# A change to a kernel

A Trainium2 kernel in raw Bass. Each change is traced through the code before it is run; then its result is given, and at the end why.

## The reference

~~~python
import numpy as np
import jax
import jax.numpy as jnp
def _softmax(x, axis=-1):
    return jax.nn.softmax(x, axis=axis)
def _gelu(x):
    return jax.nn.gelu(x, approximate=True)
def _silu(x):
    return jax.nn.silu(x)
def _sigmoid(x):
    return jax.nn.sigmoid(x)
def _layernorm(x, axis=-1, eps=1e-05):
    m = jnp.mean(x, axis=axis, keepdims=True)
    v = jnp.var(x, axis=axis, keepdims=True)
    return (x - m) / jnp.sqrt(v + eps)
def _scatter_add(tgt, idx, src, axis=0):
    return tgt.at[idx].add(src)
def _segment_sum(src, seg, n):
    return jax.ops.segment_sum(src, seg, n)
kernel_name = 'mk_seq_preln_d1_jaxref_r4_e9ffb5'
def setup_inputs(seed: int=0):
    np.random.seed(seed)
    _w = jnp.asarray
    def _L0_attn_setup():
        import jax, jax.numpy as jnp
        import numpy as np
        EMBED_DIM = 256
        NUM_HEADS = 16
        HEAD_DIM = EMBED_DIM // NUM_HEADS
        NUM_DECAYS = 2
        BATCH = 2
        SEQ = 512
        W_SCALE = 0.02
        key = jax.random.key(seed)
        ks = jax.random.split(key, 12)
        d = EMBED_DIM
        inp = {'x': jax.random.normal(ks[0], (BATCH, SEQ, d), dtype=jnp.float32), 'Wq': jax.random.normal(ks[1], (d, d), dtype=jnp.float32) * W_SCALE, 'bq': jnp.zeros((d,), dtype=jnp.float32), 'Wk': jax.random.normal(ks[2], (d, d), dtype=jnp.float32) * W_SCALE, 'bk': jnp.zeros((d,), dtype=jnp.float32), 'Wv': jax.random.normal(ks[3], (d, d), dtype=jnp.float32) * W_SCALE, 'bv': jnp.zeros((d,), dtype=jnp.float32), 'Wo': jax.random.normal(ks[4], (d, d), dtype=jnp.float32) * W_SCALE, 'bo': jnp.zeros((d,), dtype=jnp.float32), 'decay_params': jax.random.uniform(ks[5], (NUM_HEADS, NUM_DECAYS), dtype=jnp.float32), 'mix_weights': jax.random.normal(ks[6], (NUM_HEADS, NUM_DECAYS), dtype=jnp.float32)}
        return inp
    _L0_attn_in = _L0_attn_setup()
    def _L0_ffn_setup():
        import jax, jax.numpy as jnp
        import numpy as np
        EPS = 1e-05
        def _quantize(W):
            gamma = jnp.mean(jnp.abs(W))
            return jnp.clip(jnp.round(W / (gamma + EPS)), -1.0, 1.0)
        key = jax.random.key(seed)
        k_x, k_w1, k_b1, k_w2, k_b2 = jax.random.split(key, 5)
        n_embd = 256
        d_ff = 4 * n_embd
        B, S = (4, 1024)
        bound1 = 1.0 / np.sqrt(n_embd)
        bound2 = 1.0 / np.sqrt(d_ff)
        x = jax.random.normal(k_x, (B, S, n_embd), dtype=jnp.float32)
        W1 = jax.random.uniform(k_w1, (d_ff, n_embd), jnp.float32, -bound1, bound1)
        b1 = jax.random.uniform(k_b1, (d_ff,), jnp.float32, -bound1, bound1)
        W2 = jax.random.uniform(k_w2, (n_embd, d_ff), jnp.float32, -bound2, bound2)
        b2 = jax.random.uniform(k_b2, (n_embd,), jnp.float32, -bound2, bound2)
        return {'x': x, 'W1': W1, 'b1': b1, 'W2': W2, 'b2': b2}
    _L0_ffn_in = _L0_ffn_setup()
    _d = {'L0_attn_x': _L0_attn_in['x'], 'L0_attn_Wq': _L0_attn_in['Wq'], 'L0_attn_bq': _L0_attn_in['bq'], 'L0_attn_Wk': _L0_attn_in['Wk'], 'L0_attn_bk': _L0_attn_in['bk'], 'L0_attn_Wv': _L0_attn_in['Wv'], 'L0_attn_bv': _L0_attn_in['bv'], 'L0_attn_Wo': _L0_attn_in['Wo'], 'L0_attn_bo': _L0_attn_in['bo'], 'L0_attn_decay_params': _L0_attn_in['decay_params'], 'L0_attn_mix_weights': _L0_attn_in['mix_weights'], 'L0_ffn_W1': _L0_ffn_in['W1'], 'L0_ffn_b1': _L0_ffn_in['b1'], 'L0_ffn_W2': _L0_ffn_in['W2'], 'L0_ffn_b2': _L0_ffn_in['b2']}
    _x0 = _d['L0_attn_x']
    _d['L0_attn_x'] = jax.random.normal(jax.random.fold_in(jax.random.key(seed), 1), (2, 2048, 256), dtype=_x0.dtype)
    del _x0
    return _d
def reference(L0_attn_x, L0_attn_Wq, L0_attn_bq, L0_attn_Wk, L0_attn_bk, L0_attn_Wv, L0_attn_bv, L0_attn_Wo, L0_attn_bo, L0_attn_decay_params, L0_attn_mix_weights, L0_ffn_W1, L0_ffn_b1, L0_ffn_W2, L0_ffn_b2):
    def _L0_attn_ref(x, Wq, bq, Wk, bk, Wv, bv, Wo, bo, decay_params, mix_weights):
        import jax, jax.numpy as jnp
        import numpy as np
        EMBED_DIM = 256
        NUM_HEADS = 16
        HEAD_DIM = EMBED_DIM // NUM_HEADS
        NUM_DECAYS = 2
        BATCH = 2
        SEQ = 512
        W_SCALE = 0.02
        B, S, _ = x.shape
        H, D = (NUM_HEADS, HEAD_DIM)
        def proj(W, b):
            return (jnp.einsum('bse,fe->bsf', x, W) + b).reshape(B, S, H, D).transpose(0, 2, 1, 3)
        q = proj(Wq, bq)
        k = proj(Wk, bk)
        v = proj(Wv, bv)
        attn_scores = jnp.einsum('bhqd,bhkd->bhqk', q, k) / jnp.sqrt(jnp.float32(D))
        t = jnp.arange(S, dtype=jnp.float32)
        time_diffs = jnp.abs(t[:, None] - t[None, :])
        dp = jnp.clip(decay_params, 0.01, 0.9999)
        decay_masks = dp[:, :, None, None] ** time_diffs[None, None, :, :]
        mix = jax.nn.softmax(mix_weights, axis=-1)
        decay_mask = jnp.einsum('hnqk,hn->hqk', decay_masks, mix)
        attn_scores = attn_scores * decay_mask[None]
        attn_probs = jax.nn.softmax(attn_scores, axis=-1)
        out = jnp.einsum('bhqk,bhkd->bhqd', attn_probs, v)
        out = out.transpose(0, 2, 1, 3).reshape(B, S, H * D)
        return jnp.einsum('bse,fe->bsf', out, Wo) + bo
    def _L0_ffn_ref(x, W1, b1, W2, b2):
        import jax, jax.numpy as jnp
        import numpy as np
        EPS = 1e-05
        def _quantize(W):
            gamma = jnp.mean(jnp.abs(W))
            return jnp.clip(jnp.round(W / (gamma + EPS)), -1.0, 1.0)
        Wq1 = _quantize(W1)
        Wq2 = _quantize(W2)
        h = jax.nn.relu(jnp.einsum('bsd,fd->bsf', x, Wq1) + b1)
        out = jnp.einsum('bsf,df->bsd', h, Wq2) + b2
        return out
    x = L0_attn_x
    x = x + _L0_attn_ref(_layernorm(x, axis=-1), L0_attn_Wq, L0_attn_bq, L0_attn_Wk, L0_attn_bk, L0_attn_Wv, L0_attn_bv, L0_attn_Wo, L0_attn_bo, L0_attn_decay_params, L0_attn_mix_weights)
    x = x + _L0_ffn_ref(_layernorm(x, axis=-1), L0_ffn_W1, L0_ffn_b1, L0_ffn_W2, L0_ffn_b2)
    return x
_drawn_inputs = setup_inputs
def setup_inputs(seed=0):
    import zlib
    import numpy as np
    out = dict(_drawn_inputs(seed))
    spreads = {'L0_attn_bq': (0.0, 0.8),
     'L0_attn_bk': (0.0, 0.8),
     'L0_attn_bv': (0.0, 0.281),
     'L0_attn_bo': (0.0, 0.1)}
    factors = {'L0_attn_Wq': 8.0,
     'L0_attn_Wk': 8.0,
     'L0_attn_Wv': 8.0,
     'L0_attn_decay_params': 8.0,
     'L0_attn_mix_weights': 8.0,
     'L0_ffn_b1': 22.387,
     'L0_ffn_b2': 64.0}
    for name, (base, spread) in spreads.items():
        noise = np.random.default_rng([zlib.crc32(name.encode()), seed]).standard_normal(out[name].shape)
        drawn = base * np.exp(spread * noise) if base else spread * noise
        out[name] = jnp.asarray(drawn.astype(out[name].dtype))
    for name, factor in factors.items():
        out[name] = (out[name] * factor).astype(out[name].dtype)
    return out
~~~

## The kernel

This version passes the check below. Parts that the changes do not touch are left out, as marked.

~~~python
from contextlib import ExitStack
import concourse.bass as bass
from concourse import mybir
F32 = mybir.dt.float32
F16 = mybir.dt.float16
ALU = mybir.AluOpType
ACT = mybir.ActivationFunctionType
AX = mybir.AxisListType
P = 128
BATCH, SEQ, EMBED = 2, 2048, 256
HEADS, HEAD_DIM, DECAYS = 16, 16, 2
FF = 4 * EMBED
EC = EMBED // P
FC = FF // P
BLOCKS = SEQ // P
PAIRS = HEADS // 2
STEPS = BATCH * PAIRS
GROUP = 512
TILES = GROUP // P
GROUPS = BATCH * SEQ // GROUP
HALF = SEQ // 2
LEVELS = (1024, 512, 256, 128)
RAW = len(LEVELS)
ROWS = DECAYS * HEAD_DIM
SIDES = 2 * HEADS
# ... lines 26 to 31 stand in the diff
LN_EPS = 1e-5
Q_EPS = 1e-5
QUADS = 16
# ... lines 35 to 37 left out
def spread_hat(eng, scr, first, last):
    row = scr["hat_row"][first:last]
    return eng.dma_start(scr["hat"][first:last].rearrange("h p x -> p h x"),
                         row.unsqueeze(0).broadcast_to([P, last - first, 2 * P]))
class PairBuilder:
# ... lines 43 to 45 left out
        self.hi = sb("hi", [P, RAW + 1, SEQ], F16)
        self.lo = sb("lo", [P, RAW + 1, SEQ], F16)
# ... lines 48 to 64 left out
    def load_tables(self, sp, pair, done):
        half = P // 2
        tables = self.scr["table"].rearrange("(k h s) n x -> k h s n x", k=2, s=2)
        for k in range(2):
            for s in range(2):
                first = k * half + s * ROWS
# ... lines 71 to 77 left out
    def load_part(self, sp, stack, h, k, done, level, count, first, columns):
        row = (2 * k + h) * ROWS
        hi, lo = self.hi, self.lo
        for j, part in enumerate((hi, lo, hi) if k else (hi, hi, lo)):
# ... lines 82 to 98 left out
    def factors(self, level, side):
        hs = LEVELS[level]
        part = self.table[:, 2 * HALF - hs:2 * HALF] if side == 0 else self.table[:, 0:hs]
# ... lines 102 to 124 left out
    def multiply(self, ops, c):
        level, side = self.at(c)
        ops.tensor_tensor(self.source(c), self.half_view(self.qk[:], level, side),
                          self.factors(level, side), ALU.mult).then_inc(self.decayed_ready, 1)
    def cast(self, act, c, builds):
# ... lines 130 to 132 left out
        self.nc.scalar.copy(self.half_view(self.hi[:, level], level, side), self.source(c)).then_inc(self.hi_ready, 1)
    def rest(self, eng, ops, c, builds, casts=None):
        level, side = self.at(c)
        eng.wait_ge(self.hi_ready, self.CHUNKS * builds + (c + 1 if casts is None else casts))
# ... lines 137 to 143 stand in the diff
            return ctx.enter_context(nc.sbuf_tensor(name, shape, dt))
        def sem(name):
            return ctx.enter_context(nc.semaphore(name))
        wn = sb("wn", [P, 4, EC, EMBED])
        wo_turned = sb("wo_turned", [P, EC, EMBED])
        w_hi = sb("w_hi", [P, 3, EC, EMBED], F16)
        w_lo = sb("w_lo", [P, 3, EC, EMBED], F16)
        bv_all = sb("bv_all", [P, EMBED])
# ... lines 152 to 174 left out
        turn = ctx.enter_context(nc.psum_tensor("turn", [P, EC, GROUP], F32))
        v_bank = ctx.enter_context(nc.psum_tensor("v_bank", [P, 2, 512], F32))
        qk_bank = ctx.enter_context(nc.psum_tensor("qk_bank", [P, 4, GROUP], F32))
# ... lines 178 to 180 left out
        w_turned, w_taken, w_lo_ready = sem("w_turned"), sem("w_taken"), sem("w_lo_ready")
# ... lines 182 to 186 left out
        rows_in = [sem(f"first_rows{g}") for g in range(4)]
# ... lines 188 to 259 left out
        def _(pool):
# ... lines 261 to 279 left out
            while n < HALF // 2:
                ins = nc.gpsimd.tensor_tensor(power[:, :, n + 1:2 * n + 1], power[:, :, 1:1 + n],
                                              power[:, :, n:n + 1].broadcast_to([SIDES, DECAYS, n]), ALU.mult)
                down = power[:, :, 2 * HALF - n:2 * HALF]
                ins = nc.gpsimd.tensor_tensor(power[:, :, 2 * HALF - 2 * n:2 * HALF - n], down,
# ... lines 285 to 302 left out
            for at, n, first in sides:
                nc.gpsimd.tensor_tensor(hat_part[:, at:at + n], power[0:HEADS, 0, first:first + n],
                                        mix_hat[:, 0:1].broadcast_to([HEADS, n]), ALU.mult)
                ins = nc.gpsimd.tensor_tensor(hat[:, at:at + n], power[0:HEADS, 1, first:first + n],
# ... lines 307 to 313 left out
        def _(dve):
            steps = [0]
            def first(ins):
# ... lines 317 to 324 left out
            def measure(g):
# ... lines 326 to 335 left out
                nc.vector.tensor_scalar(rstd[:, u], mv[:, u, :, 1], LN_EPS, None, ALU.add).then_inc(sqrt_in, 1)
            def invert(g):
# ... lines 338 to 340 left out
                nc.vector.scalar_tensor_tensor(out=shift[:, u], in0=mv[:, u, :, 0], scalar=-1.0, in1=rstd[:, u],
                                               op0=ALU.mult, op1=ALU.mult).then_inc(shift_ready, 1)
            def x_t_of(g):
                dve.wait_ge(xt_act, g + 1)
# ... lines 345 to 352 stand in the diff
                if g >= 2:
                    dve.wait_ge(stored[u], STORES * QUADS * (g // 2))
                for h in range(2):
                    dve.wait_ge(v_done, 2 * g + h + 1)
                    nc.vector.tensor_tensor(v_out[:, u, 2 * h:2 * h + 2], v_bank[:, h].rearrange("p (t e) -> p t e", t=2),
                                            lead(bv_all[:], 2), ALU.add).then_inc(v_taken, 1)
            def product(c):
                if c == 2:
                    dve.wait_ge(tables_in, 4 * QUADS)
                    for g in (0, 1):
                        dve.wait_ge(rows_in[g], 2 * QUADS)
                if c == 3:
                    for g in (2, 3):
                        dve.wait_ge(rows_in[g], 2 * QUADS)
# ... lines 367 to 375 left out
            first(nc.vector.tensor_reduce(mix_hm[:], mix_h[:], AX.X, ALU.max))
            nc.vector.tensor_scalar(mix_h[:], mix_h[:], mix_hm[:, 0:1], None, ALU.subtract).then_inc(mix_diff, 1)
            measure(1)
            w_rest(0, 2)
            dve.wait_ge(bias_in, 3 * QUADS)
            nc.vector.tensor_scalar(kbias[:], k_bias_in[:], SCALE, None, ALU.mult)
            nc.vector.tensor_scalar(qbias[:], q_bias_in[:], SCALE, None, ALU.mult).then_inc(bias_ready, 1)
            first(nc.vector.tensor_scalar(bv_all[:], bv_all[:], W_SCALE, None, ALU.mult))
            x_t_of(0)
# ... lines 385 to 390 stand in the diff
            first(nc.vector.tensor_scalar(mix_h[:], mix_h[:], mix_hm[:, 0:1], None, ALU.mult))
            first(nc.vector.tensor_scalar(mix_hat[:], mix_h[0:HEADS], 0.5, None, ALU.mult))
            nc.vector.memset(mix_h[0:HEADS], 1.0).then_inc(mix_ready, 1)
            def body(g, between=(), behind=()):
# ... lines 395 to 397 left out
                if g + 1 < GROUPS:
# ... lines 399 to 413 left out
        def _(act):
# ... lines 415 to 420 left out
            act.dma_start(bv_all[:], bass.AP(a["bv"].tensor, 0, [[0, P], [1, EMBED]])).then_inc(bias_in, QUADS)
# ... lines 422 to 426 left out
            def normal(g):
                u = g % 2
                act.wait_ge(shift_ready, g + 1)
                for t in range(TILES):
                    tile = x[:, g % XBUFS, t]
                    ins = nc.scalar.activation(tile, tile, ACT.Identity, bias=shift[:, u, t:t + 1],
                                               scale=rstd[:, u, t:t + 1])
                ins.then_inc(hat_done, 1)
            def x_t_of(g):
                act.wait_ge(turned, g + 1)
                if g >= 2:
                    act.wait_ge(qk_done, 4 * (g - 1))
# ... lines 439 to 449 stand in the diff
                if k == 0 and g >= 2:
                    act.wait_ge(stored[u], STORES * QUADS * (g // 2))
                    if g - 2 < HALF_GROUPS:
                        act.wait_ge(rows_in[g - 2], 2 * QUADS)
                for m in range(2):
                    act.wait_ge(qk_done, 4 * g + 2 * k + m + 1)
                    nc.scalar.activation(out[:, u, m], qk_bank[:, 2 * k + m], ACT.Identity, bias=bias[:, m:m + 1],
                                         scale=SCALE / W_SCALE).then_inc(taken, 1)
            def cast(c):
                if c == 0:
                    for g in (0, 1):
                        act.wait_ge(rows_in[g], 2 * QUADS)
                if c == 1:
                    for g in (2, 3):
                        act.wait_ge(rows_in[g], 2 * QUADS)
# ... lines 465 to 502 left out
        def _(pe):
            def turn_x(g):
# ... lines 505 to 507 left out
                for c in range(EC):
                    for t in range(TILES):
                        last = nc.tensor.transpose(turn[:, c, t * P:(t + 1) * P], x[:, g % XBUFS, t, c * P:(c + 1) * P], ident[:])
                last.then_inc(turned, 1)
            def turn_w(m):
                pe.wait_ge(w_in[m], QUADS)
                for ec in range(EC):
                    for fc in range(EC):
                        src = wo_turned if m == 3 else wn[:, m]
                        last = nc.tensor.transpose(qk_bank[:, m, (ec * EC + fc) * P:(ec * EC + fc + 1) * P],
                                                   src[:, fc, ec * P:(ec + 1) * P], ident[:])
                last.then_inc(w_turned, 1)
            def body(g):
                u = g % 2
                pe.wait_ge(xt_dve, g + 1)
                if g == 0:
                    pe.wait_ge(w_lo_ready, 1)
                if g >= 1:
                    pe.wait_ge(v_taken, 2 * g)
                parts = [(c, x_part, w_part) for c in range(EC)
                         for x_part, w_part in ((xt_hi, w_hi), (xt_lo, w_hi), (xt_hi, w_lo))]
                for t in range(TILES):
                    for j, (c, x_part, w_part) in enumerate(parts):
                        last = nc.tensor.matmul(v_bank[:, t // 2, (t % 2) * EMBED:(t % 2 + 1) * EMBED],
                                                x_part[:, u, c, t * P:(t + 1) * P], w_part[:, 2, c],
                                                start=(j == 0), stop=(j == len(parts) - 1), skip_group_check=True)
                    if t % 2:
                        last.then_inc(v_done, 1)
                if g + 1 < GROUPS:
# ... lines 537 to 543 stand in the diff
                    if k == 2 and g >= 1:
                        pe.wait_ge(q_taken, 2 * g)
                    for j, (c, x_part, w_part) in enumerate(parts):
                        last = nc.tensor.matmul(qk_bank[:, k], w_part[:, w, c, m * P:(m + 1) * P], x_part[:, u, c],
                                                start=(j == 0), stop=(j == len(parts) - 1))
                    last.then_inc(qk_done, 1)
# ... lines 550 to 558 left out
SLOTS = BLOCKS * 2
UNIT_SLOTS = BLOCKS // 2
UNITS = 4
LEAD = UNIT_SLOTS + 4
RING = 3
# ... lines 564 to 567 left out
EXPS = 2 * SLOTS
# ... lines 569 to 583 left out
def score_parts(block, side):
    at = block * P
    parts = []
    for level, hs in enumerate(LEVELS):
        mate = (at // hs) ^ 1
        for col in range(mate * hs, (mate + 1) * hs, min(hs, 512)):
            parts.append((level, col, min(hs, 512)))
# ... lines 591 to 597 stand in the diff
        def sb(name, shape, dt=F32):
            return ctx.enter_context(nc.sbuf_tensor(name, shape, dt))
        def sem(name):
            return ctx.enter_context(nc.semaphore(name))
        q_stack = [builder.q_stack, sb("q_stack1", [STACK + MAXROWS, 2, RAW + 1, HALF], F16)]
        k_stack = [builder.k_stack, sb("k_stack1", [STACK + MAXROWS, RAW + 1, SEQ], F16)]
        probs = sb("probs", [P, 4, HALF])
        diag = [sb(f"diag{h}", [P, BLOCKS, P]) for h in range(2)]
        mask = [sb(f"mask{h}", [P, P]) for h in range(2)]
        v_ones = [sb(f"v_ones{h}", [P, BLOCKS, ROWS]) for h in range(2)]
# ... lines 608 to 617 left out
        heads_out = sb("heads_out", [P, 2, 512])
        tile = [ctx.enter_context(nc.psum_tensor(f"tile{t}", [P, 2, 512], F32)) for t in range(2)]
        ring = ctx.enter_context(nc.psum_tensor("ring", [P, RING + 1, 512], F32))
# ... lines 621 to 626 stand in the diff
        z = sb("z", [P, TILES, EMBED])
        z_hi = sb("z_hi", [P, EC, GROUP], F16)
        z_lo = sb("z_lo", [P, EC, GROUP], F16)
        hidden = probs[:].rearrange("p b (f x) -> p (b f) x", x=GROUP)
        h_hi = diag[1][:].rearrange("p b x -> p (b x)").bitcast(F16).rearrange("p (f x) -> p f x", f=FC)
        h_lo = builder.qk[:].bitcast(F16).rearrange("p (f x) -> p f x", f=FC)
# ... lines 633 to 643 left out
        attn = ring[:, 0:2].rearrange("p b (t e) -> p (b t) e", e=EMBED)
# ... lines 645 to 649 left out
        exp_done = sem("exp_done")
        probs_used = sem("probs_used")
        ring_full = sem("ring_full")
        ring_free = sem("ring_free")
        acc_full, acc_free = sem("acc_full"), sem("acc_free")
# ... lines 655 to 658 left out
        rows_in = sem("rows_in")
        diag_ready = sem("diag_ready")
# ... lines 661 to 666 left out
        v_in = [sem(f"v_in{h}") for h in range(2)]
# ... lines 668 to 673 left out
        w_turned, w_taken = sem("ffn_w_turned"), sem("ffn_w_taken")
# ... lines 675 to 681 left out
            return ring[:, (TOTAL_BANK + q) % RING]
        sums_loaded = [sem(f"sums_loaded{u}") for u in range(2)]
# ... lines 684 to 689 stand in the diff
        z_hi_ready, z_lo_ready = sem("z_hi_ready"), sem("z_lo_ready")
        up_done, up_taken, h_lo_ready = sem("up_done"), sem("up_taken"), sem("h_lo_ready")
# ... lines 692 to 715 left out
        def _(sp):
# ... lines 717 to 866 left out
            for g in range(GROUPS):
# ... lines 868 to 879 left out
                if g == 1:
# ... lines 881 to 884 left out
                    sp.wait_ge(rows_in, QUADS * UNITS * STEPS)
            store_result(GROUPS - 1)
            for u in range(2):
                sp.wait_ge(stored[u], GROUPS // 2 * QUADS)
        @block.gpsimd
        def _(pool):
# ... lines 891 to 894 left out
            def diag_minus_max(h, half, count):
                pool.wait_ge(max_ready, count)
                part = diag[h][:, half * UNIT_SLOTS:(half + 1) * UNIT_SLOTS]
                nc.gpsimd.tensor_tensor(part, part, row_max[:, half].unsqueeze(2).broadcast_to([P, UNIT_SLOTS, P]),
                                        ALU.subtract).then_inc(diag_ready, 1)
            def add_out_bias(g):
                pool.wait_ge(x_loaded[g % 2], QUADS * (g // 2 + 1))
                nc.gpsimd.tensor_tensor(x_in[:, g % 2], x_in[:, g % 2], lead(keep["bo_all"][:], TILES), ALU.add
                                        ).then_inc(x_bias_ready, 1)
            def divide(g):
                u = g % 2
                pool.wait_ge(sums_loaded[u], 2 * EC * QUADS * (g // 2 + 1))
                nc.gpsimd.tensor_tensor(heads[u], sums_in[u][:, :, 0], sums_in[u][:, :, 1], ALU.add
                                        ).then_inc(sums_added, 1)
# ... lines 909 to 914 stand in the diff
                    steps[0] += 1
                    ins.then_inc(b2_step, 1)
                    pool.wait_ge(b2_step, steps[0])
                b2_all = keep["b2_all"]
                nc.gpsimd.memset(pick[:], 0.0)
                nc.gpsimd.memset(b2_rows[:], 0.0)
                then(nc.gpsimd.tensor_copy(b2_part[:, 0], b2_all[:]))
                then(nc.gpsimd.tensor_tensor(b2_rest[:], b2_all[:], b2_part[:, 0], ALU.subtract))
# ... lines 923 to 930 left out
            pool.sem_inc(diag_ready, 1)
            diag_minus_max(0, 0, 1)
            def step(i, o, more):
                for u in range(1, UNITS + 1 if more else UNITS):
# ... lines 935 to 940 left out
                    diag_minus_max((u // 2) % 2, u % 2, UNITS * i + u + 1)
                    if not more and u == 1:
# ... lines 943 to 951 stand in the diff
            def cast(c, builds):
                if c == 0:
# ... lines 954 to 963 left out
                act.wait_ge(sqrt_in, g + 1)
                nc.scalar.activation(rstd[:], rstd[:], ACT.Sqrt).then_inc(sqrt_out, 1)
# ... lines 966 to 971 stand in the diff
                nc.scalar.activation(h_hi[:, f], up(f), ACT.Relu, bias=bias)
                nc.scalar.activation(hidden[:, f], up(f), ACT.Relu, bias=bias).then_inc(up_taken, 1)
            act.sem_inc(acc_free, 1)
# ... lines 975 to 977 left out
            for h in range(2):
                rows = k_stack[h][STACK:STACK + MAXROWS, 0:RAW].rearrange("p l x -> p (l x)")
                nc.scalar.copy(rows, unit[STACK:STACK + MAXROWS].broadcast_to([MAXROWS, RAW * SEQ])
# ... lines 981 to 987 left out
            act.sem_inc(exp_done, 2)
            def step(i, o, more):
                def take_unit(u):
                    act.wait_ge(acc_full, UNITS * i + u + 1)
                    act.wait_ge(out_stored[u % 2], QUADS * (2 * i + u // 2 + 1))
                    nc.scalar.copy(heads_out[:, u % 2], acc[:]).then_inc(acc_free, 1)
                for s in range(SLOTS):
                    act.wait_ge(probs_used, SLOTS * o + s + 1)
                    for t in (2 * s, 2 * s + 1):
# ... lines 997 to 999 left out
                        act.wait_ge(tile_full, EXPS * o + t + 1)
                        nc.scalar.activation(probs[:, t % 4], tile[t % 2][:].rearrange("p a b -> p (a b)"), ACT.Exp,
                                             scale=1.0 / (SCALE * SCALE * HEAD_DIM ** 0.5)).then_inc(exp_done, 1)
# ... lines 1003 to 1011 left out
                if o == STEPS - 1:
                    take_unit(UNITS - 1)
            for_steps(step)
            for g in range(GROUPS):
                for f in range(FC):
# ... lines 1017 to 1022 stand in the diff
        def _(dve):
            def ring_bank(n):
                return ring[:, n % RING]
            def max_block(slot, b, i, o=0):
                h, q = b // BLOCKS % 2, b % BLOCKS
                out = part_max[:, b // UNIT_SLOTS % 2, b % UNIT_SLOTS]
                for k in range(ITEMS):
                    n = ring_item(slot, k)
                    if q == 0 and k == ITEMS - 1:
                        dve.wait_ge(mask_in[h], QUADS * (i + 1 + b // SLOTS))
# ... lines 1033 to 1038 left out
                    nc.vector.tensor_tensor_reduce(out=diag[h][:, q], in0=ring_bank(n)[:, 3 * P:4 * P], in1=mask[h][:],
                                                   scale=1.0, scalar=-3.0e38, op0=ALU.mult, op1=ALU.max,
                                                   accum_out=out[:, 4:5]).then_inc(ring_free, 1)
            def finish_max(par, seen, count):
                dve.wait_ge(blocks_seen, seen)
                if count is not None:
                    dve.wait_ge(diag_ready, count)
                nc.vector.tensor_reduce(row_max[:, par], part_max[:, par], AX.X, ALU.max).then_inc(max_ready, 1)
            def split_max(slot, unit_count, more=True, o=0):
                n = turn_item(slot, more)
                dve.wait_ge(ring_full, RING_STEP * o + n + AHEAD_ITEMS + 1)
                if unit_count is not None:
                    dve.wait_ge(rows_in, QUADS * unit_count)
                src = ring_bank(n)[0:MAXROWS * LO_ROWS, 0:P]
                nc.vector.tensor_scalar(max_rows[:], src, -1.0 / MAXUNIT, None, ALU.mult).then_inc(max_seen, 1)
                dve.wait_ge(max_seen, (unit_count if unit_count is not None else 0) + 1)
                nc.vector.scalar_tensor_tensor(out=max_rows[LO_ROWS:], in0=src[LO_ROWS:], scalar=-1.0 / MAXUNIT,
                                               in1=max_rows[LO_ROWS:], op0=ALU.mult,
                                               op1=ALU.subtract).then_inc(ring_free, 1)
            def invert(g):
# ... lines 1059 to 1061 left out
                    dve.wait_ge(inv_stored[u], QUADS * (g // 2))
                nc.vector.tensor_tensor(p_sums[:], p_sums_in[:, u, 0], p_sums_in[:, u, 1], ALU.add).then_inc(p_sums_added, 1)
                dve.wait_ge(p_sums_added, g + 1)
# ... lines 1065 to 1082 stand in the diff
                ins.then_inc(stats_ready, 1)
            def variance(g):
                dve.wait_ge(stats_ready, g + 1)
# ... lines 1086 to 1089 left out
                nc.vector.tensor_scalar(rstd[:], mv[:, :, 1], LN_EPS, None, ALU.add).then_inc(sqrt_in, 1)
# ... lines 1091 to 1100 left out
            def rest_z(g):
                dve.wait_ge(z_hi_ready, g + 1)
                nc.vector.tensor_tensor(z_lo[:], turn, z_hi[:], ALU.subtract).then_inc(z_lo_ready, 1)
            def rest_h(g, f):
                dve.wait_ge(up_taken, FC * g + f + 1)
                nc.vector.tensor_tensor(h_lo[:, f], hidden[:, f], h_hi[:, f], ALU.subtract).then_inc(h_lo_ready, 1)
# ... lines 1107 to 1179 left out
            for g in range(GROUPS):
# ... lines 1181 to 1194 left out
                rest_h(g, 3)
                if more:
# ... lines 1197 to 1202 stand in the diff
        @block.tensor
        def _(pe):
            def max_scores(slot, b, ks, i, o=0):
                h, q = b // BLOCKS % 2, b % BLOCKS
                q0 = q * P % HALF
                parts = score_parts(q, None)
                banks = [[parts[0]], [parts[1]], [parts[2]], parts[3:]]
                for k in ks:
                    n = ring_item(slot, k)
                    if n + AHEAD_ITEMS - RING + 1 > 0:
                        pe.wait_ge(ring_free, RING_STEP * o + n + AHEAD_ITEMS - RING + 1)
                    need = {(0, 0): (k_in[h][0], q_in[h][0][0]), (0, 3): (k_in[h][1], q_in[h][0][1]),
                            (UNIT_SLOTS, 0): (q_in[h][1][0],), (UNIT_SLOTS, 3): (q_in[h][1][1],)}.get((q, k), ())
                    for done in need:
                        pe.wait_ge(done, PART_DMAS * QUADS * (i + 1 + b // SLOTS))
                    if (q, k) == (0, 3):
                        pe.wait_ge(raw_in[h], 2 * PART_DMAS * QUADS * (i + 1 + b // SLOTS))
                    col = 0
                    for j, (level, first, width) in enumerate(banks[k]):
                        for r in range(0, P, QUARTER):
                            last = nc.tensor.matmul(ring[r:r + QUARTER, n % RING, col:col + width],
                                                    q_stack[h][0:STACK, q // UNIT_SLOTS, level, q0 + r:q0 + r + QUARTER],
                                                    k_stack[h][0:STACK, level, first:first + width],
                                                    start=(j == 0), stop=True, skip_group_check=True)
                        if k == ITEMS - 1 and j == 0 and slot >= 0 and slot % BLOCKS == BLOCKS - 1:
                            last.then_inc(stack_free[slot // BLOCKS], 1)
                        col += width
                    last.then_inc(ring_full, 1)
            def turn_max(slot, count, more=True, o=0):
# ... lines 1232 to 1234 left out
                for r in range(0, MAXROWS * LO_ROWS, QUARTER):
                    last = nc.tensor.matmul(ring[r:r + QUARTER, n % RING, 0:P],
                                            max_repeated[:].rearrange("p r b -> p (r b)")[:, r:r + QUARTER], ident[:],
                                            start=True, stop=True, skip_group_check=True)
                last.then_inc(ring_full, 1)
            def scores(t, o):
                u, kb = t // BLOCKS, t % BLOCKS
                h, half = u // 2, u % 2
                pe.wait_ge(exp_done, EXPS * o + t + 1)
                started = set()
                for level, first, width in score_parts(kb, half):
                    col = first - half * HALF
                    bank, at = col // 512, col % 512
                    out = tile[t % 2][:, bank, at:at + width]
                    for r in range(0, P, QUARTER):
                        if level == RAW:
                            last = nc.tensor.matmul(out[r:r + QUARTER], diag[h][:, kb, r:r + QUARTER], ident[:],
                                                    start=bank not in started, stop=True, skip_group_check=True)
                        else:
                            last = nc.tensor.matmul(out[r:r + QUARTER],
                                                    k_stack[h][:, level, kb * P + r:kb * P + r + QUARTER],
                                                    q_stack[h][:, half, level, col:col + width],
# ... lines 1257 to 1289 stand in the diff
                for c in range(EC):
                    for t in range(TILES):
                        last = nc.tensor.transpose(turn[:, c, t * P:(t + 1) * P], z[:, t, c * P:(c + 1) * P], ident[:])
                last.then_inc(turned, 1)
            def up_product(g, f):
                if f == 0:
                    pe.wait_ge(z_hi_ready, g + 1)
                if g == 0 and f == 0:
                    pe.wait_ge(w_taken, W_TURNS // 2)
                if FC * g + f >= 4:
                    pe.wait_ge(up_taken, FC * g + f - 3)
                for part in (z_hi, z_lo):
                    if f == 0 and part is z_lo:
                        pe.wait_ge(z_lo_ready, g + 1)
                    for c in range(EC):
                        last = nc.tensor.matmul(up(f), w1t[:, c, f * P:(f + 1) * P], part[:, c],
                                                start=(part is z_hi and c == 0), stop=(part is z_lo and c == EC - 1))
                last.then_inc(up_done, 1)
            def down_bias(g):
                if g == 0:
                    pe.wait_ge(b2_ready, 1)
                    pe.wait_ge(w_taken, W_TURNS)
                    pe.wait_ge(acc_free, UNITS * STEPS + 1)
                else:
                    pe.wait_ge(result_ready, g)
                for t in range(TILES):
                    nc.tensor.matmul(down[:, t], pick[:], b2_rows[:], start=(t % 2 == 0), stop=False,
                                     skip_group_check=True)
            def down_product(g, f):
                pe.wait_ge(h_lo_ready, FC * g + f + 1)
                for part in (h_hi, h_lo):
                    for t in range(TILES):
                        last = nc.tensor.matmul(down[:, t], part[:, f, t * P:(t + 1) * P], w2t[:, f], start=False,
# ... lines 1323 to 1328 left out
            def turn_w(q):
# ... lines 1330 to 1334 left out
                if q >= RING:
                    pe.wait_ge(w_taken, q - RING + 1)
                for j in range(4):
# ... lines 1338 to 1342 left out
                    last = nc.tensor.matmul(turn_bank(q)[:, j * P:(j + 1) * P], src, keep["ident16"][:],
                                            start=(j == 0), stop=True, skip_group_check=True)
                last.then_inc(w_turned, 1)
            pe.sem_inc(probs_used, 2)
            pe.sem_inc(stack_free[1], 1)
            for s in range(-LEAD, 0):
                max_scores(s, s + LEAD, range(ITEMS), 0)
                if s % UNIT_SLOTS == TURN_SLOT and s + LEAD >= UNIT_SLOTS:
                    turn_max(s, 1)
            pe.wait_ge(const_ready, 2)
            pe.wait_ge(ones_ready, 2)
# ... lines 1354 to 1382 stand in the diff
                        attn_product(0)
                    if not more and s == TOTAL_SLOT:
# ... lines 1385 to 1409 left out
def build(nc, a, out):
    scr = {
# ... lines 1412 to 1414 left out
        "v": nc.dram_tensor("v_scratch", [BATCH, P, BLOCKS, EMBED], F32).ap(),
        "table": nc.dram_tensor("table_scratch", [SIDES, DECAYS, 2 * HALF], F32).ap(),
        "hat_row": nc.dram_tensor("hat_row_scratch", [HEADS, 2 * P], F32).ap(),
        "hat": nc.dram_tensor("hat_scratch", [HEADS, P, 2 * P], F32).ap(),
        "out": nc.dram_tensor("out_scratch", [BATCH, 2, HEADS, P, GROUP], F32).ap(),
    }
    with ExitStack() as ctx:
# ... lines 1422 to 1428 stand in the diff
                                  lambda name: scores.enter_context(nc.semaphore(name)))
            token_block(nc, a, keep, builder, scr)
            attention_and_ffn_block(nc, a, keep, builder, scr, out)
# ... lines 1432 to 1445 left out
~~~

## The check

Each version is built for the chip and then run in the instruction-level simulator with its race detector on. The run must end, and the outputs must be finite and agree with the reference within bounds. A version can fail by a data race, a semaphore race, a deadlock, NaN or inf, wrong values, a read of memory that it has not written, or a refusal by the build. The simulator fills memory that was never written with NaN and refuses most reads of bytes that still belong to an earlier tile.

## Change 1, to the kernel above

~~~diff
--- before.py
+++ after.py
@@ -26,6 +26,7 @@
 STACK = 3 * ROWS
 MAXROWS = 2
 QUARTER = 32
+AV_COLS = 256
 SCALE = 32.0
 W_SCALE = 64.0
 MAXUNIT = 1024.0
@@ -137,7 +138,7 @@
         ops.tensor_tensor(self.half_view(self.lo[:, level], level, side), self.source(c),
                                      self.half_view(self.hi[:, level], level, side), ALU.subtract).then_inc(self.lo_ready, 1)
 def token_block(nc, a, keep, builder, scr):
-    ident, wot = keep["ident"], keep["wot"]
+    ident, wo_hi, wo_lo = keep["ident"], keep["wo_hi"], keep["wo_lo"]
     XBUFS = 4
     with ExitStack() as ctx:
         def sb(name, shape, dt=F32):
@@ -345,8 +346,9 @@
                 nc.vector.tensor_tensor(xt_lo[:, g % 2], turn[:], xt_hi[:, g % 2], ALU.subtract).then_inc(xt_dve, 1)
             def w_rest(k, m):
                 dve.wait_ge(w_taken, k + 1)
-                nc.vector.scalar_tensor_tensor(out=w_lo[:, m].rearrange("p c f -> p (c f)"), in0=qk_bank[:, m],
-                                               scalar=W_SCALE, in1=w_hi[:, m].rearrange("p c f -> p (c f)"),
+                hi, lo = (wo_hi[:], wo_lo[:]) if m == 3 else (w_hi[:, m], w_lo[:, m])
+                nc.vector.scalar_tensor_tensor(out=lo.rearrange("p c f -> p (c f)"), in0=qk_bank[:, m],
+                                               scalar=W_SCALE, in1=hi.rearrange("p c f -> p (c f)"),
                                                op0=ALU.mult, op1=ALU.subtract).then_inc(w_lo_ready, 1)
             def take_v(g):
                 u = g % 2
@@ -385,6 +387,7 @@
             invert(1)
             w_rest(1, 1)
             w_rest(2, 0)
+            w_rest(3, 3)
             dve.wait_ge(mix_exp, 1)
             first(nc.vector.tensor_reduce(mix_hm[:], mix_h[:], AX.X, ALU.add))
             first(nc.vector.reciprocal(mix_hm[:], mix_hm[:]))
@@ -439,11 +442,9 @@
                 nc.scalar.copy(xt_hi[:, g % 2], turn[:]).then_inc(xt_act, 1)
             def take_w(k, m):
                 act.wait_ge(w_turned, k + 1)
-                if m == 3:
-                    nc.scalar.copy(wot[:].rearrange("p c f -> p (c f)"), qk_bank[:, m]).then_inc(w_taken, 1)
-                else:
-                    nc.scalar.activation(w_hi[:, m].rearrange("p c f -> p (c f)"), qk_bank[:, m], ACT.Copy,
-                                         scale=W_SCALE).then_inc(w_taken, 1)
+                out = wo_hi[:] if m == 3 else w_hi[:, m]
+                nc.scalar.activation(out.rearrange("p c f -> p (c f)"), qk_bank[:, m], ACT.Copy,
+                                     scale=W_SCALE).then_inc(w_taken, 1)
             def take(g, k):
                 u = g % 2
                 out, bias, taken = ((k_out, kbias, k_taken), (q_out, qbias, q_taken))[k]
@@ -537,7 +538,7 @@
                     turn_x(g + 1)
                 if g == 0:
                     pe.wait_ge(w_taken, 4)
-                    pe.wait_ge(w_lo_ready, 3)
+                    pe.wait_ge(w_lo_ready, 4)
                 for k, (w, m) in enumerate(((1, 0), (1, 1), (0, 0), (0, 1))):
                     if k == 0 and g >= 1:
                         pe.wait_ge(k_taken, 2 * g)
@@ -591,7 +592,7 @@
     parts.append((RAW, at, P))
     return [p for p in parts if side is None or p[1] // HALF == side]
 def attention_and_ffn_block(nc, a, keep, builder, scr, out):
-    ident, wot = keep["ident"], keep["wot"]
+    ident, wo_hi, wo_lo = keep["ident"], keep["wo_hi"], keep["wo_lo"]
     w1t, w2t = builder.w_turned()
     PART = HEADS * GROUP // P
     with ExitStack() as ctx:
@@ -621,6 +622,8 @@
         acc = ring[:, RING]
         sums_in, early_inv = builder.sums_home()
         heads = [sums_in[u][:, :, 0] for u in range(2)]
+        heads_hi = [sums_in[u][:, :, 1].bitcast(F16)[:, :, 0:GROUP] for u in range(2)]
+        heads_lo = [sums_in[u][:, :, 1].bitcast(F16)[:, :, GROUP:2 * GROUP] for u in range(2)]
         inv_all = [early_inv, sb("inv_next", [P, EC, GROUP])[:]]
         x_in = diag[0][:].rearrange("p b x -> p (b x)").rearrange("p (u t e) -> p u t e", u=2, t=TILES)
         y = builder.decayed[:].rearrange("p u (t e) -> p u t e", t=TILES)
@@ -684,6 +687,7 @@
         x_loaded = [sem(f"x_loaded2_{u}") for u in range(2)]
         stored = [sem(f"out_done{u}") for u in range(2)]
         sums_added, heads_ready, x_bias_ready = sem("sums_added"), sem("heads_ready"), sem("x_bias_ready")
+        heads_hi_ready, heads_lo_ready = sem("heads_hi_ready"), sem("heads_lo_ready")
         attn_done, y_ready, stats_ready, mv_ready = sem("attn_done"), sem("y_ready"), sem("stats_ready"), sem("mv_ready")
         sqrt_in, sqrt_out, rstd_ready = sem("sqrt_in2"), sem("sqrt_out2"), sem("rstd_ready")
         z_ready, turned = sem("z_ready"), sem("turned2")
@@ -909,6 +913,10 @@
                 pool.wait_ge(inv_in[u], EC * QUADS * (g // 2 + 1))
                 pool.wait_ge(sums_added, g + 1)
                 nc.gpsimd.tensor_tensor(heads[u], heads[u], inv_all[u], ALU.mult).then_inc(heads_ready, 1)
+                pool.wait_ge(heads_ready, g + 1)
+                nc.gpsimd.tensor_copy(heads_hi[u], heads[u]).then_inc(heads_hi_ready, 1)
+                pool.wait_ge(heads_hi_ready, g + 1)
+                nc.gpsimd.tensor_tensor(heads_lo[u], heads[u], heads_hi[u], ALU.subtract).then_inc(heads_lo_ready, 1)
             def split_out_bias():
                 steps = [0]
                 def then(ins):
@@ -943,9 +951,10 @@
                         split_out_bias()
                     if not more and u == 2:
                         divide(0)
-                        divide(1)
             for_steps(step)
-            for g in range(GROUPS):
+            add_out_bias(0)
+            divide(1)
+            for g in range(1, GROUPS):
                 add_out_bias(g)
         @block.scalar
         def _(act):
@@ -966,6 +975,10 @@
             def split_z(g):
                 act.wait_ge(turned, g + 1)
                 nc.scalar.copy(z_hi[:], turn[:]).then_inc(z_hi_ready, 1)
+            def split_heads(g):
+                u = g % 2
+                act.wait_ge(heads_ready, g + 1)
+                nc.scalar.copy(heads_hi[u], heads[u]).then_inc(heads_hi_ready, 1)
             def relu(g, f):
                 bias = keep["b1_col"][:, f:f + 1]
                 act.wait_ge(up_done, FC * g + f + 1)
@@ -1017,6 +1030,8 @@
                     relu(g, f)
                     if f == 3 and g + 1 < GROUPS:
                         root(g + 1)
+                    if f == 4 and g + 2 < GROUPS:
+                        split_heads(g + 2)
                 if g + 1 < GROUPS:
                     split_z(g + 1)
         @block.vector
@@ -1065,18 +1080,25 @@
                 nc.vector.reciprocal(inv[:, u], p_sums[:]).then_inc(inv_ready, 1)
             def divide(g):
                 u = g % 2
+                if g == 2:
+                    dve.wait_ge(heads_lo_ready, 2)
                 dve.wait_ge(sums_loaded[u], 2 * EC * QUADS * (g // 2 + 1))
                 nc.vector.tensor_tensor(heads[u], sums_in[u][:, :, 0], sums_in[u][:, :, 1], ALU.add
                                         ).then_inc(sums_added, 1)
                 dve.wait_ge(inv_in[u], EC * QUADS * (g // 2 + 1))
                 dve.wait_ge(sums_added, g + 1)
                 nc.vector.tensor_tensor(heads[u], heads[u], inv_all[u], ALU.mult).then_inc(heads_ready, 1)
+            def rest_heads(g):
+                u = g % 2
+                dve.wait_ge(heads_hi_ready, g + 1)
+                nc.vector.tensor_tensor(heads_lo[u], heads[u], heads_hi[u], ALU.subtract).then_inc(heads_lo_ready, 1)
             def residual(g):
                 dve.wait_ge(attn_done, g + 1)
                 dve.wait_ge(x_bias_ready, g + 1)
                 if g >= 2:
                     dve.wait_ge(result_ready, g - 1)
-                nc.vector.tensor_tensor(y[:, g % 2], attn, x_in[:, g % 2], ALU.add).then_inc(y_ready, 1)
+                nc.vector.scalar_tensor_tensor(out=y[:, g % 2], in0=attn, scalar=1.0 / W_SCALE, in1=x_in[:, g % 2],
+                                               op0=ALU.mult, op1=ALU.add).then_inc(y_ready, 1)
                 dve.wait_ge(y_ready, g + 1)
                 for t in range(TILES):
                     ins = nc.vector.bn_stats(stats[:, t], y[:, g % 2, t])
@@ -1197,6 +1219,8 @@
                     normal(g + 1)
                 for f in range(4, FC):
                     rest_h(g, f)
+                    if f == 5 and g + 2 < GROUPS:
+                        rest_heads(g + 2)
                 if more:
                     rest_z(g + 1)
             add_down(GROUPS - 1)
@@ -1257,33 +1281,40 @@
                                                     start=bank not in started, stop=True, skip_group_check=True)
                     started.add(bank)
                 last.then_inc(tile_full, 1)
-            def products(j, o):
+            def products(j, o, parts):
                 u = j // UNIT_SLOTS
                 h = u // 2
                 for par in range(2):
-                    t = 2 * j + par
-                    pe.wait_ge(exp_done, EXPS * o + t + 3)
-                    for qt in range(2):
-                        row = (2 * par + qt) * ROWS
-                        last = nc.tensor.matmul(acc[row:row + ROWS], v_ones[h][:, t % BLOCKS],
-                                                probs[:, t % 4, qt * 512:(qt + 1) * 512],
-                                                start=(j % UNIT_SLOTS == 0), stop=(j % UNIT_SLOTS == UNIT_SLOTS - 1),
-                                                skip_group_check=True)
-                        if j % UNIT_SLOTS == UNIT_SLOTS - 1 and (par, qt) == (0, 1):
-                            last.then_inc(probs_used, 1)
-                last.then_inc(acc_full if j % UNIT_SLOTS == UNIT_SLOTS - 1 else probs_used, 1)
+                    pe.wait_ge(exp_done, EXPS * o + 2 * j + par + 3)
+                for part in parts:
+                    columns = slice(part * AV_COLS, (part + 1) * AV_COLS)
+                    for par in range(2):
+                        t = 2 * j + par
+                        for qt in range(2):
+                            row = (2 * par + qt) * ROWS
+                            first = qt * 512 + part * AV_COLS
+                            last = nc.tensor.matmul(acc[row:row + ROWS, columns], v_ones[h][:, t % BLOCKS],
+                                                    probs[:, t % 4, first:first + AV_COLS],
+                                                    start=(j % UNIT_SLOTS == 0), stop=(j % UNIT_SLOTS == UNIT_SLOTS - 1),
+                                                    skip_group_check=True)
+                            if part == 1 and j % UNIT_SLOTS == UNIT_SLOTS - 1 and (par, qt) == (0, 1):
+                                last.then_inc(probs_used, 1)
+                if 1 in parts:
+                    last.then_inc(acc_full if j % UNIT_SLOTS == UNIT_SLOTS - 1 else probs_used, 1)
             def attn_product(g):
-                pe.wait_ge(heads_ready, g + 1)
+                pe.wait_ge(heads_lo_ready, g + 1)
                 if g == 0:
                     pe.wait_ge(ring_free, turn_taken(2 * UNIT_SLOTS + TURN_SLOT, False, STEPS - 1))
                 if g == 1:
                     pe.wait_ge(w_taken, W_TURNS)
                 if g >= 1:
                     pe.wait_ge(z_lo_ready, g)
+                parts = [(c, part, w) for c in range(EC)
+                         for part, w in ((heads_hi, wo_hi), (heads_lo, wo_hi), (heads_hi, wo_lo))]
                 for t in range(TILES):
-                    for c in range(EC):
-                        last = nc.tensor.matmul(attn[:, t], heads[g % 2][:, c, t * P:(t + 1) * P], wot[:, c],
-                                                start=(c == 0), stop=(c == EC - 1), skip_group_check=True)
+                    for j, (c, part, w) in enumerate(parts):
+                        last = nc.tensor.matmul(attn[:, t], part[g % 2][:, c, t * P:(t + 1) * P], w[:, c],
+                                                start=(j == 0), stop=(j == len(parts) - 1), skip_group_check=True)
                 last.then_inc(attn_done, 1)
             def turn_z(g):
                 pe.wait_ge(z_ready, g + 1)
@@ -1354,29 +1385,35 @@
             def step(i, o, more):
                 for s in range(SLOTS):
                     ahead = more or s + LEAD < SLOTS
-                    if ahead:
-                        max_scores(s, s + LEAD, (0, 1), i, o)
-                    if s % UNIT_SLOTS == 0:
-                        u = s // UNIT_SLOTS
-                        pe.wait_ge(rows_in, QUADS * (UNITS * i + u + 1))
-                        pe.wait_ge(diag_ready, UNITS * i + u + 2)
-                    scores(2 * s, o)
-                    if ahead:
-                        max_scores(s, s + LEAD, (2,), i, o)
-                    scores(2 * s + 1, o)
+                    j = s if s == SLOTS - 1 and o == STEPS - 1 else s - 1
+                    def ahead_scores(k):
+                        if ahead:
+                            max_scores(s, s + LEAD, (k,), i, o)
+                    def tile_scores(par):
+                        if par == 0 and s % UNIT_SLOTS == 0:
+                            u = s // UNIT_SLOTS
+                            pe.wait_ge(rows_in, QUADS * (UNITS * i + u + 1))
+                            pe.wait_ge(diag_ready, UNITS * i + u + 2)
+                        scores(2 * s + par, o)
+                    def with_values(part):
+                        if j < 0 and o > 0:
+                            products(SLOTS - 1, o - 1, (part,))
+                        if j >= 0:
+                            if part == 0 and j % UNIT_SLOTS == 0:
+                                pe.wait_ge(acc_free, UNITS * i + j // UNIT_SLOTS + 1)
+                            if part == 0 and j % (2 * UNIT_SLOTS) == 0:
+                                pe.wait_ge(v_in[j // (2 * UNIT_SLOTS)], QUADS * (i + 1))
+                            products(j, o, (part,))
+                    ahead_scores(0)
+                    tile_scores(0)
+                    ahead_scores(1)
+                    tile_scores(1)
                     if s == SLOTS - 1 and o == STEPS - 1:
-                        products(s - 1, o)
-                    if ahead:
-                        max_scores(s, s + LEAD, (3,), i, o)
-                    j = s if s == SLOTS - 1 and o == STEPS - 1 else s - 1
-                    if j < 0 and o > 0:
-                        products(SLOTS - 1, o - 1)
-                    if j >= 0:
-                        if j % UNIT_SLOTS == 0:
-                            pe.wait_ge(acc_free, UNITS * i + j // UNIT_SLOTS + 1)
-                        if j % (2 * UNIT_SLOTS) == 0:
-                            pe.wait_ge(v_in[j // (2 * UNIT_SLOTS)], QUADS * (i + 1))
-                        products(j, o)
+                        products(s - 1, o, (0, 1))
+                    ahead_scores(2)
+                    with_values(0)
+                    ahead_scores(3)
+                    with_values(1)
                     if s % UNIT_SLOTS == TURN_SLOT and (more or s + UNIT_SLOTS < SLOTS):
                         turn_max(s, UNITS * i + s // UNIT_SLOTS + 2, more, o)
                     if not more and s == ATTN_SLOT:
@@ -1422,7 +1459,7 @@
         def sb(name, shape, dt=F32):
             return ctx.enter_context(nc.sbuf_tensor(name, shape, dt))
         keep = {"ident": sb("ident", [P, P]), "ident16": sb("ident16", [P, P], F16),
-                "wot": sb("wot", [P, EC, EMBED]), "bo_all": sb("bo_all", [P, EMBED]), "b2_all": sb("b2_all", [P, EMBED]),
+                "wo_hi": sb("wo_hi", [P, EC, EMBED], F16), "wo_lo": sb("wo_lo", [P, EC, EMBED], F16), "bo_all": sb("bo_all", [P, EMBED]), "b2_all": sb("b2_all", [P, EMBED]),
                 "b1_col": sb("b1_col", [P, FC])}
         with ExitStack() as scores:
             builder = PairBuilder(nc, scr, lambda name, shape, dt=F32: scores.enter_context(nc.sbuf_tensor(name, shape, dt)),
~~~

### Trace

1. Hunks in order.
 - `AV_COLS = 256` is new.
 - Both blocks unpack `wo_hi, wo_lo` in place of `wot`.
 - `w_rest` gains m == 3, and `w_rest(3, 3)` is added on VectorE. It reads `qk_bank[:, 3]` and increments `w_lo_ready`.
 - `take_w` writes `wo_hi` scaled by 64.
 - PE `body(0)` waits `w_lo_ready` 4.
 - `heads_hi` and `heads_lo` are F16 views of `sums_in[u][:, :, 1]`, with semaphores `heads_hi_ready` and `heads_lo_ready`.
 - Pool `divide` also makes the two parts, and `divide(1)` moves behind `add_out_bias(0)`.
 - ACT gets `split_heads`. VectorE gets `rest_heads`, a wait in `divide(2)`, and a 1/64 in `residual`.
 - `products` is cut into two column parts of `acc`. `attn_product` does three F16 terms.
 - PE `step` is reordered. `keep` swaps `wot` for two F16 tensors.

2. Space in `keep`: `wot` was 2*256*4 = 2048 bytes per partition. `wo_hi` and `wo_lo` are 1024 each, so the sum is unchanged.

3. Does PE overwrite `qk_bank[:, 3]` before `w_rest(3, 3)` reads it? The first product there comes after `pe.wait_ge(w_lo_ready, 4)`. Calls (0,2), (1,1), (2,0), (3,3) give exactly 4 increments. The new VectorE wait is `w_taken` 4, which PE already needs for its first q/k product. ACT's call order for `take_w` is left out. The operands are one PSUM input and one SBUF input with an F16 SBUF output, the form used for the other three weights.

4. Scale: `wo_hi + wo_lo` is 64*Wo. `attn` is therefore 64 times the projection, and `residual` multiplies it by `1.0 / W_SCALE` and adds `x_in`, which carries the unscaled bias. The terms hi*hi, lo*hi and hi*lo leave an error near 2^-22. This is consistent.

5. Heads views: the F32 slice `[P, EC, GROUP]` read as F16 is `[P, EC, 1024]`. Halves 0:512 and 512:1024 are disjoint. Both lie over the second summand, which is dead once `sums_added` has been reached; Pool waits `sums_added` g+1 and then `heads_ready` g+1 before writing `heads_hi`. The SP reload of `sums_in[u]` is left out. It has to respect PE's reads of `heads[u]` in the old kernel, and `attn_done` now also covers the F16 reads.

6. Can mixed increments meet a wait? Pool gives counts 1 and 2 of `sums_added`, `heads_ready`, `heads_hi_ready` and `heads_lo_ready`. VectorE `divide(2)` first waits `heads_lo_ready` 2, which follows all of Pool's increments. ACT's third `heads_hi_ready` follows `heads_ready` 3, hence that same chain. `rest_heads(2)` waits `heads_hi_ready` 3. The counts are ordered.

7. Cycle at the tail: ACT after `relu(g, 4)` waits `heads_ready` g+3. VectorE reaches `rest_h(g, 5)` and then `rest_heads(g + 2)`. It must have issued `divide(g + 2)` earlier. The printed end of its loop, from `normal(g + 1)` onward, has no `divide`, so the call lies in the omitted lines before it. No cycle shows. Pool `divide(1)` now depends on `x_loaded[0]`; SP's order is left out.

8. PE `step` counts: at slot s, `scores(2 * s + 1)` waits `exp_done` 2s+2. That needs the exps of slot s-1, which need `probs_used` = s, i.e. 2 + (s-2) from products up to j = s-3. Products of j = s-1 wait up to 2(s-1)+1+3 = 2s+2, and ACT needs `probs_used` s for those exps. Both are available. `probs_used` is incremented only in part 1, after part 0 in PE order, so probs are not freed early. At j%8 == 7 there are one `probs_used` and one `acc_full`, as before. For s = 31 in the last step, `products(30, o, (0, 1))` precedes both halves of j = 31. No deadlock appears.

9. Accumulation flags in `products`. `acc = ring[:, RING]` is one 2 KiB bank. Rows `(2 * par + qt) * ROWS` are 0, 32, 64 and 96, one quadrant each. Formerly one matmul per quadrant and j covered all 512 columns, so `start` at j%8 == 0 came once per quadrant per unit. Now each quadrant gets two matmuls, columns 0:256 and 256:512, both with `start=(j % UNIT_SLOTS == 0)`. By the Trainium skill's PSUM page, a first-in-group matmul clears the written bits of the whole bank in the quadrants it touches, not only its own columns, and a matmul without the flag overwrites where the bit is clear.

10. By hand, quadrant 0, unit 0.
 - j=0 part 0, start: bits cleared, columns 0:256 hold block 0's product, their bits set.
 - j=0 part 1, start: all bits of the bank in quadrant 0 cleared, then columns 256:512 written and their bits set. Data in 0:256 stays, with bits clear.
 - j=1 part 0, no start: bits of 0:256 are clear, so block 2's product overwrites block 0's and sets the bits.
 - j=1 part 1: bits set, so block 2 adds to block 0. Correct.
 - j=2..7: both halves add.
 At the end, columns 0:256 hold blocks 2,4,...,14 and columns 256:512 hold 0,2,...,14. Quadrants 64 and 96 (par 1) likewise lose block 1.

11. Does anything restore the bits or the lost part? Only PE matmuls write `acc` here; ACT copies it out and changes no bits. `skip_group_check=True` is set, so the group check does not speak. `v_bank` also starts twice in one bank per quadrant, but there each half finishes its six terms before the other begins, so a clear costs nothing. `down_bias` starts only at `t % 2 == 0`. In `products` the two groups stay open together over eight values of j, which is the bad case.

12. Size: half of all queries in every head lose key blocks 0 and 1, 256 of 2048 keys, in numerator and normaliser alike. The ratio stays finite, as the other 14 blocks remain. With Wq and Wk scaled by 8, q and k have spread near 2.6 and scores near 7 before decay, so the softmax is peaked, and queries whose strong keys lie in those blocks are plainly wrong. That error passes through Wo, layernorm and the ternary FFN. It is far above rounding.

13. Weighing: the rewritten orders, counts and new views hold on the printed lines; the omitted SP and ACT orders leave a small doubt. The cleared bits are certain on every schedule, raise no error and leave no unwritten data. The forecast is a run that ends with finite but wrong outputs.

Verdict before the run: it gives wrong values (chance of passing: 3 in 100).

### Result

The version gave wrong values.

~~~text
output 0 (2, 2048, 256): relative error 1.266e-01 (under 2e-2 is asked for); farthest at (1, 95, 146): -150.798583984375 for 285.0935363769531
~~~

## Trying a fix

Steps 9 and 10 found it. The relative error 1.266e-01 is finite and wrong, and the farthest point, (1, 95, 146), is query 95, inside columns 0:256. The repair must let only part 0's matmul clear each quadrant's written bits when a unit begins.

~~~diff
--- before.py
+++ after.py
@@ -1296,5 +1296,5 @@
                             last = nc.tensor.matmul(acc[row:row + ROWS, columns], v_ones[h][:, t % BLOCKS],
                                                     probs[:, t % 4, first:first + AV_COLS],
-                                                    start=(j % UNIT_SLOTS == 0), stop=(j % UNIT_SLOTS == UNIT_SLOTS - 1),
+                                                    start=(part == 0 and j % UNIT_SLOTS == 0), stop=(j % UNIT_SLOTS == UNIT_SLOTS - 1),
                                                     skip_group_check=True)
                             if part == 1 and j % UNIT_SLOTS == UNIT_SLOTS - 1 and (par, qt) == (0, 1):
~~~

Part 0 clears the bank's bits in its quadrant before part 1 is issued, so part 1's first matmul finds columns 256:512 clear and overwrites stale data; every later product adds in both halves. `max_scores` already starts a bank this way. No count or space changes. The remaining risk is a second error in the F16 heads split that the wrong values hid. Chance of passing: 92 in 100.

The patched version passed the check.

The pass confirms that the second start was the whole fault the check could see; the patched version was not run on a chip. The patch cures it and gives up no part of the change, since both column parts and the new order in `step` stay. "The repair must let only part 0's matmul" is too strong: zeroing `acc` before each unit and setting no start flag would also do, at the price of extra ordering.

## Why change 1 failed

The deciding rule is the Trainium skill's PSUM page: a first matmul clears the written bits over bank × quadrant, and a matmul without the flag overwrites where the bit is clear. Before the change one 512-column matmul per quadrant and j left nothing beside it to clear. A chip would silently give the same kind of wrong sums by that page's measurements (not run).

The trace in hindsight. The forecast of the run was right. Steps 9 and 10 decided it, by cause as well as outcome, and they hold. Recounted: `ROWS` = 32, so one quadrant per row group; 8 values of j per unit; `exp_done` 2s+2 against the seed of 2; `heads_lo_ready` 1 and 2 from Pool; six terms per `v_bank` column range.

Step 8's reason for the probs is incomplete. At j%8 == 7 the `probs_used` increment sits on (par, qt) == (0, 1), before par 1's two part 1 matmuls read their buffer of `probs`. ACT's next write of that buffer also waits for the `tile_full` of `scores(2 * (j + 2) + 1)`, which PE issues after those reads, so the conclusion holds.

Steps 3, 5 and 7 leaned on left-out orders: ACT's `take_w` calls, SP's reloads of `sums_in`, VectorE's `divide` calls. The patched version differs from the failing one only in the start flag, so its pass settles these doubts as far as the simulator checks; for the chip they remain not run.

To carry over. When two accumulation groups share a PSUM bank and quadrant, as the column parts of a split matmul do, check that no matmul with the start flag is issued there while another group has a partial sum that later matmuls must add to. With disjoint columns, a start flag on only the first matmul issued there is one way to ensure it.
